# A change to a kernel

A Trainium2 kernel in Tile for eight cores. Each change is traced through the code before it is run; then its result is given, and at the end why.

## The inputs

From the reference program:

~~~python
kernel_name = 'mk_adj_preln_d2_adj_128_7e5ce6'
_drawn_inputs = setup_float32
def setup_float32(seed: int = 0):
    np.random.seed(seed)
    _w = jnp.asarray
    def _rec_inputs():
        import jax
        import jax.numpy as jnp
        _gk = jax.random.key(0)
        x = -0.000929 + 1 * jax.random.normal(jax.random.fold_in(_gk, 1), (3327, 128), jnp.float32)
        _w = (1.0 + jnp.arange(3327, dtype=jnp.float32)) ** -0.5
        _w = _w / _w.mean()
        _pij = jnp.clip(0.00120228 * _w[:, None] * _w[None, :], 0.0, 1.0)
        _a = jax.random.uniform(jax.random.fold_in(_gk, 2), (3327, 3327)) < _pij
        _a = jnp.logical_or(_a, jnp.eye(3327, dtype=bool))
        _af = _a.astype(jnp.float32)
        _af = _af * jax.random.uniform(jax.random.fold_in(_gk, 3), (3327, 3327), jnp.float32, 0.05, 1)
        adj = _af
        return x, adj
    x, adj = _rec_inputs()
    def _L0_gnn_setup():
        import jax, jax.numpy as jnp
        import numpy as np
        N = 8192
        F = 128
        key = jax.random.key(0)
        k1, k2, k3 = jax.random.split(key, 3)
        x = jax.random.normal(k1, (N, F), dtype=jnp.float32)
        adj = jax.random.uniform(k2, (N, N), dtype=jnp.float32)
        limit = float(np.sqrt(6.0 / (F + F)))
        weight = jax.random.uniform(k3, (F, F), dtype=jnp.float32, minval=-limit, maxval=limit)
        return {'x': x, 'adj': adj, 'weight': weight}
    _L0_gnn_all = _L0_gnn_setup()
    _L0_gnn_in = {k: v for k, v in _L0_gnn_all.items() if k in ('weight', )}
    del _L0_gnn_all
    def _L1_gnn_setup():
        import jax, jax.numpy as jnp
        import numpy as np
        N = 1024
        D = 128
        H = 8
        key = jax.random.key(0)
        ks = jax.random.split(key, 7)
        s = (D * H) ** (-0.5)
        return {'x': jax.random.normal(ks[0], (N, D), dtype=jnp.float32), 'spatial_encoding': jax.random.normal(ks[1], (N, N), dtype=jnp.float32), 'edge_encoding': jax.random.normal(ks[2], (N, N), dtype=jnp.float32), 'Wq': jax.random.normal(ks[3], (D * H, D), dtype=jnp.float32) * s, 'Wk': jax.random.normal(ks[4], (D * H, D), dtype=jnp.float32) * s, 'Wv': jax.random.normal(ks[5], (D * H, D), dtype=jnp.float32) * s, 'Wo': jax.random.normal(ks[6], (D, D * H), dtype=jnp.float32) * s}
    _L1_gnn_all = _L1_gnn_setup()
    _L1_gnn_in = {k: v for k, v in _L1_gnn_all.items() if k in ('Wq', 'Wk', 'Wv', 'Wo', )}
    del _L1_gnn_all
    return {
        "x": x,
        "adj": adj,
        "L0_gnn_weight": _L0_gnn_in["weight"],
        "L1_gnn_Wq": _L1_gnn_in["Wq"],
        "L1_gnn_Wk": _L1_gnn_in["Wk"],
        "L1_gnn_Wv": _L1_gnn_in["Wv"],
        "L1_gnn_Wo": _L1_gnn_in["Wo"],
    }
def setup_float32(seed=0):
    import zlib
    import numpy as np
    out = dict(_drawn_inputs(seed))
    spreads = {}
    factors = {'L1_gnn_Wq': 8.0, 'L1_gnn_Wk': 8.0, 'L1_gnn_Wv': 6.345, 'L1_gnn_Wo': 8.0}
    for name, (base, spread) in spreads.items():
        noise = np.random.default_rng([zlib.crc32(name.encode()), seed]).standard_normal(out[name].shape)
        drawn = base * np.exp(spread * noise) if base else spread * noise
        out[name] = jnp.asarray(drawn.astype(out[name].dtype))
    for name, factor in factors.items():
        out[name] = (out[name] * factor).astype(out[name].dtype)
    return out
def setup_inputs():
    return {k: jnp.asarray(v).astype(jnp.bfloat16) for k, v in setup_float32(0).items()}
~~~

## The kernel

This version passes the check below.

~~~python
from contextlib import ExitStack
import concourse.bass as bass
from concourse import mybir
from concourse.masks import make_identity
AF = mybir.ActivationFunctionType
ALU = mybir.AluOpType
AX = mybir.AxisListType
BF = mybir.dt.bfloat16
F32 = mybir.dt.float32
I32 = mybir.dt.int32
ET = mybir.EngineType
PSUM = bass.MemoryType.PSUM
N = 3327
NP = 3328
T = 26
HD = 16
SC = 128.0 ** -0.5
GROUPS = [list(range(8))]
LX = 3568
PIECES = [1, 1, 1, 1, 2, 2, 3, 3, 4, 4, 4]
S_MAX = 40.0
L_LO, L_HI = 1e-10, 1e30
def input_shard_spec():
    return {}
def rows(t):
    return 128 if t < T - 1 else 127
def kernel(tc, ins, outs):
    nc = tc.nc
    x, adj, w0 = ins["x"], ins["adj"], ins["L0_gnn_weight"]
    wq, wk, wv, wo = (ins["L1_gnn_W" + c] for c in "qkvo")
    out = outs[0]
    pid = nc.partition_id()
    row_m = pid * 416
    row_l = nc.s_assert_within(pid * 416 + 415 - (pid + 1) // 8, 0, N - 1)
    row_x = nc.s_assert_within(pid * 416 - (pid + 7) // 8, 0, N - 1)
    starts = [sum(PIECES[:k]) for k in range(len(PIECES))]
    e_dram = [nc.dram_tensor("e_dram%d" % k, [n, 128, NP], BF) for k, n in enumerate(PIECES)]
    def e_of(t):
        k = max(k for k in range(len(PIECES)) if starts[k] <= t)
        return e_dram[k][t - starts[k]]
    ctx = ExitStack()
    with ctx:
        const = ctx.enter_context(tc.tile_pool(name="const", bufs=1))
        ident = const.tile([128, 128], BF, name="ident")
        make_identity(nc, ident[:])
        identf = const.tile([128, 128], F32, name="identf")
        make_identity(nc, identf[:])
        epsc = const.tile([128, 1], F32, name="epsc")
        nc.vector.memset(epsc[:], -0.5)
        hmask = const.tile([128, HD], F32, name="hmask")
        nmask = const.tile([128, 1], F32, name="nmask")
        iz = const.tile([128, 384], BF, name="iz")
        izv = const.tile([128, 272], BF, name="izv")
        izo = const.tile([128, 272], BF, name="izo")
        qT = const.tile([128, LX], BF, name="qT")
        kT = const.tile([128, LX], BF, name="kT")
        gq = const.tile([128, 27, HD, 8], BF, name="gq")
        gk = const.tile([128, 27, HD, 8], BF, name="gk")
        gv = const.tile([128, 8, 417], BF, name="gv")
        wvT = const.tile([128, 8, 128], BF, name="wvT")
        xT = const.tile([128, 417], BF, name="xT")
        vsb = const.tile([128, HD, T, 9], BF, name="vsb")
        wot = const.tile([128, 8, 128], BF, name="wot")
        ohat = const.tile([128, 8, 417], BF, name="ohat")
        oT = const.tile([128, 417], BF, name="oT")
        xx = const.tile([105, 4, 128], F32, name="xx")
        esb = const.tile([128, T, 416], BF, name="esb")
        ex = const.tile([104, 8, 128], BF, name="ex")
        okc = const.tile([128, 12], F32, name="okc")
        ep = ctx.enter_context(tc.tile_pool(name="ep", bufs=4))
        e_tiles = {}
        def load_e(pr, t):
            e = ep.tile([128, NP], BF, name="e")
            nc.sync.dma_start(e[0:rows(t), :], e_of(t)[0:rows(t), :])
            e_tiles[pr, t] = e
        with tc.tile_pool(name="p0", bufs=1) as p0, tc.tile_pool(name="p0w", bufs=2) as p0w, \
                tc.tile_pool(name="ps0", bufs=6, space=PSUM) as ps0, \
                tc.tile_pool(name="ps1", bufs=2, space=PSUM) as ps1, \
                tc.manual_schedule(engines={ET.PE, ET.Activation, ET.DVE, ET.Pool}):
            adjw = p0.tile([105, 4, 4, 832], BF, name="adjw")
            nc.gpsimd.memset(adjw[:, 3, :, 831:832], 0.0)
            xw = p0.tile([105, 4, 128], BF, name="xw")
            for c in range(4):
                n = 832 if c < 3 else 831
                nc.sync.dma_start(adjw[0:103, c, :, 0:n], adj[bass.ds(row_m, 412), 832 * c:832 * c + n].rearrange("(p k) m -> p k m", k=4))
            for c in range(4):
                n, m0 = 832 if c < 3 else 831, 832 * c
                nc.scalar.dma_start(adjw[103:104, c, 0:3, 0:n], adj[bass.ds(row_m + 412, 3), m0:m0 + n].rearrange("(p k) m -> p k m", p=1))
                nc.scalar.dma_start(adjw[103:104, c, 3:4, 0:n], adj[bass.ds(row_l, 1), m0:m0 + n].rearrange("(p k) m -> p k m", p=1))
                nc.gpsimd.dma_start(adjw[104:105, c, :, 0:n], adj[bass.ds(row_x, 1), m0:m0 + n].unsqueeze(1).to_broadcast([1, 4, n]))
            nc.gpsimd.dma_start(xw[103:104, 0:3, :], x[bass.ds(row_m + 412, 3), :].rearrange("(p k) f -> p k f", p=1))
            nc.gpsimd.dma_start(xw[103:104, 3:4, :], x[bass.ds(row_l, 1), :].rearrange("(p k) f -> p k f", p=1))
            nc.gpsimd.dma_start(xw[104:105], x[bass.ds(row_x, 1), :].unsqueeze(1).to_broadcast([1, 4, 128]))
            nc.gpsimd.dma_start(xw[0:103], x[bass.ds(row_m, 412), :].rearrange("(p k) f -> p k f", k=4))
            wn = {}
            for nm, w in (("q", wq), ("k", wk), ("v", wv)):
                wn[nm] = p0.tile([128, 8, 128], BF, name="wn" + nm)
                nc.sync.dma_start(wn[nm][:], w[:, :].rearrange("(b p) f -> p b f", p=128))
            w0s = p0.tile([128, 128], BF, name="w0s")
            nc.sync.dma_start(w0s[:], w0[:, :])
            won = p0.tile([128, 128, 8], BF, name="won")
            nc.sync.dma_start(won[:], wo[:, :].rearrange("c (j h) -> c j h", h=8))
            nc.gpsimd.memset(iz[:], 0.0)
            nc.gpsimd.tensor_copy(iz[:, 128:256], ident[:])
            nc.gpsimd.tensor_copy(izv[:], iz[:, bass.ds(112 - 16 * pid, 272)])
            nc.gpsimd.tensor_copy(izo[:], iz[:, bass.ds(16 * pid, 272)])
            nc.gpsimd.memset(ex[96:104, :, :], 0.0)
            nc.gpsimd.memset(vsb[:, :, :, 8:9], 1.0)
            spin = p0.tile([128, 512], BF, name="spin")
            nc.vector.memset(spin[:], 1.0)
            pw = ps1.tile([128, 512], F32, name="pw", tag="a")
            for k in range(11):
                nc.tensor.matmul(pw[:], lhsT=spin[:, 0:128], rhs=spin[:], start=True, stop=True)
            nc.vector.tensor_reduce(hmask[:], identf[:].rearrange("p (i h) -> p i h", h=8), AX.X, ALU.add)
            nc.vector.tensor_scalar(nmask[:], identf[:, 127:128], -1.0, 1.0, ALU.mult, ALU.add)
            def pool_rsqrt(dst, src):
                nc.gpsimd.tensor_tensor(dst, src, epsc[0:105, :].to_broadcast([105, 4]), ALU.pow)
            def ln_stats(src):
                st = p0w.tile([105, 4, 6], F32, name="st")
                mv = p0w.tile([105, 4, 2], F32, name="mv")
                rs = p0w.tile([105, 4], F32, name="rs")
                for k in range(4):
                    nc.vector.bn_stats(st[:, k, :], src[:, k, :])
                for k in range(4):
                    nc.vector.bn_aggr(mv[:, k, :], st[:, k, :])
                nc.vector.tensor_scalar_add(mv[:, :, 1], mv[:, :, 1], 1e-5)
                pool_rsqrt(rs[:], mv[:, :, 1])
                return mv, rs
            def ln_apply(dst, src, mv, rs):
                for k in range(4):
                    nc.vector.tensor_scalar(dst[:, k, :], src[:, k, :], mv[:, k, 0:1], rs[:, k:k + 1], ALU.subtract, ALU.mult)
            dgp = p0.tile([105, 4, 4], F32, name="dgp")
            junk = p0.tile([105, 832], BF, name="junk")
            adjT = p0.tile([104, 32, 420], BF, name="adjT")
            pas = {}
            def degree(c):
                nc.vector.tensor_reduce(dgp[:, 0:2, c], adjw[:, c, 0:2, :], AX.X, ALU.add)
                for k in (2, 3):
                    nc.scalar.activation(junk[:], adjw[:, c, k, :], AF.Copy, accum_out=dgp[:, k, c:c + 1])
            def turn(v):
                pa = ps0.tile([104, 2, 4, 106], BF, name="pa", tag="tr")
                for u in (2 * v, 2 * v + 1):
                    for k in range(4):
                        nc.tensor.transpose(pa[:, u - 2 * v, k, 0:105], adjw[:, u // 8, k, 416 * (u // 4 % 2) + u % 4:416 * (u // 4 % 2) + 416:4], ident[0:105, 0:105])
                pas[v] = pa
            def keep(v, act=False):
                cp = nc.scalar.copy if act else nc.vector.tensor_copy
                cp(adjT[:, 2 * v:2 * v + 2, :].rearrange("m u (k p) -> m u k p", k=4), pas[v][:, :, :, 0:105])
            def expand(t2):
                pe = ps0.tile([128, 2, 4, 104], BF, name="pe", tag="tr")
                for t in (t2, t2 + 1):
                    for k in range(4):
                        a = 0
                        while a < 128:
                            c, o = divmod(128 * t + a, 832)
                            n = min(128 - a, 832 - o)
                            nc.tensor.transpose(pe[a:a + n, t - t2, k, :], adjw[0:104, c, k, o:o + n], ident[0:104, 0:104])
                            a += n
                nc.scalar.activation(esb[:, t2:t2 + 2, :].rearrange("m t (p k) -> m t k p", k=4), pe[:], AF.Exp, scale=2.0)
            def send(k0, k1):
                with tc.collective(replica_groups=GROUPS, shared_outs=[e_dram[k][:, :, :] for k in range(k0, k1)], sems=k1 - k0) as cc:
                    incs = []
                    for kk in range(k0, k1 + 1):
                        if kk < k1:
                            incs.append(sum(cc.remote_dma_broadcast_einops(
                                e_dram[kk][t].rearrange("p (r n) -> p r n", r=8), esb[:, starts[kk] + t, :],
                                remote_sem=cc.sems[kk - k0], repeat="R p n -> S p R n") for t in range(PIECES[kk])))
                        if kk > k0:
                            cc.wait_inc(cc.sems[kk - 1 - k0], incs[kk - 1 - k0], acquire=[e_dram[kk - 1][:, :, :]])
            hw = p0.tile([105, 4, 128], BF, name="hw")
            mv, rs = ln_stats(xw)
            degree(0)
            for v in range(4):
                turn(v)
            keep(0)
            keep(1, True)
            ln_apply(hw, xw, mv, rs)
            degree(1)
            for v in range(4, 8):
                turn(v)
            keep(4, True)
            degree(2)
            keep(2)
            keep(3)
            keep(7, True)
            for v in range(8, 12):
                turn(v)
            degree(3)
            dinw = p0.tile([105, 4], F32, name="dinw")
            nc.vector.tensor_reduce(dinw[:], dgp[:], AX.X, ALU.add)
            nc.vector.tensor_scalar_add(dinw[:], dinw[:], 1.0 + 1e-8)
            pool_rsqrt(dinw[:], dinw[:])
            keep(5)
            keep(6)
            keep(9, True)
            keep(11, True)
            for v in range(12, 16):
                turn(v)
            hsw = p0.tile([105, 4, 128], BF, name="hsw")
            for k in range(4):
                nc.vector.tensor_scalar(hsw[:, k, :], hw[:, k, :], 0.0, dinw[:, k:k + 1], ALU.max, ALU.mult)
            hsa = p0.tile([104, 8, 512], BF, name="hsa")
            with tc.collective(replica_groups=GROUPS, shared_outs=[hsa[:]], sems=1) as cc:
                (recv,) = cc.sems
                inc = cc.remote_dma_broadcast_einops(hsa[:], hsw[0:104].rearrange("p k f -> p (k f)"), remote_sem=recv, repeat="R p f -> S p R f")
                cc.wait_inc(recv, inc, acquire=[hsa[:]])
            for v in (8, 10, 12, 14):
                keep(v)
            for v in (13, 15):
                keep(v, True)
            for t2 in range(0, 2, 2):
                expand(t2)
            send(0, 2)
            wT = {}
            for nm in "qkv":
                pz = ps0.tile([128, 8, 128], BF, name="pz", tag="tr")
                for b in range(8):
                    nc.tensor.transpose(pz[:, b, :], wn[nm][:, b, :], ident[:])
                wT[nm] = wvT if nm == "v" else p0.tile([128, 8, 128], BF, name="wT" + nm)
                nc.vector.tensor_copy(wT[nm][:], pz[:].rearrange("f b q -> f (b q)").rearrange("f (j h) -> f h j", h=8))
            pz = ps0.tile([128, 8, 128], BF, name="pz", tag="tr")
            for h in range(8):
                nc.tensor.transpose(pz[:, h, :], won[:, :, h], ident[:])
            nc.vector.tensor_copy(wot[:], pz[:])
            for t2 in range(2, 10, 2):
                expand(t2)
            pag = ps1.tile([128, 420], F32, name="pag", tag="a")
            for k in range(4):
                nc.tensor.matmul(pag[:, 105 * k:105 * k + 105], lhsT=hsw[:, k, :], rhs=ident[0:105, 0:105],
                                 start=(k == 0), stop=False, skip_group_check=True)
            for u in range(32):
                nc.tensor.matmul(pag[:], lhsT=hsa[:, u // 4, 128 * (u % 4):128 * (u % 4) + 128], rhs=adjT[:, u, :], start=False, stop=(u == 31), skip_group_check=True)
            agT = p0.tile([128, 420], BF, name="agT")
            nc.vector.tensor_copy(agT[:], pag[:])
            po = ps1.tile([105, 4, 128], F32, name="po", tag="a")
            for k in range(4):
                nc.tensor.matmul(po[:, k, :], lhsT=agT[:, 105 * k:105 * k + 105], rhs=w0s[:], start=True, stop=True)
            for k in range(4):
                nc.scalar.activation(xx[:, k, :], po[:, k, :], AF.Relu, scale=dinw[:, k:k + 1])
            for k in range(4):
                nc.vector.tensor_add(xx[:, k, :], xx[:, k, :], xw[:, k, :])
            h2 = p0.tile([105, 4, 128], BF, name="h2")
            mv, rs = ln_stats(xx)
            ln_apply(h2, xx, mv, rs)
            for t2 in range(10, T, 2):
                expand(t2)
            for t in range(2):
                load_e(0, t)
            send(2, len(PIECES))
            ph = ps1.tile([128, 4, 106], BF, name="ph", tag="a")
            for k in range(4):
                nc.tensor.transpose(ph[:, k, 0:105], h2[:, k, :], ident[0:105, 0:105])
            nc.vector.tensor_scalar_max(xT[:, 1:417].rearrange("f (p k) -> f k p", k=4), ph[:, :, 0:104], 0.0)
            nc.vector.tensor_scalar_max(xT[:, 0:1], ph[:, 0, 104:105], 0.0)
            def project(nm, g, acts):
                pl = ps1.tile([128, 8, HD], F32, name="pl", tag="a")
                for h in range(8):
                    pg = ps0.tile([128, 417], F32, name="pg", tag="tr")
                    nc.tensor.matmul(pg[:], lhsT=wT[nm][:, h, :], rhs=xT[:], start=True, stop=True)
                    cp = nc.scalar.copy if h in acts else nc.vector.tensor_copy
                    cp(g[:, 0:26, :, h].rearrange("j t i -> j i t"), pg[:, 0:416].rearrange("j (i t) -> j i t", i=HD))
                for h in range(8):
                    nc.tensor.matmul(pl[:, h, :], lhsT=wT[nm][:, h, :], rhs=xT[:, 26:417:26], start=True, stop=True)
                nc.vector.tensor_copy(g[:, 26, :, :].rearrange("j i h -> j h i"), pl[:])
            def lay(g, dst, cp):
                for t0 in range(0, 27, 8):
                    n = min(8, 27 - t0)
                    pt = ps0.tile([128, 8, 128], BF, name="pt", tag="tr")
                    for t in range(n):
                        nc.tensor.transpose(pt[:, t, :], g[:, t0 + t, :, :].rearrange("j i h -> j (i h)"), ident[:])
                    cp(dst[:, bass.ds(16 * pid + 128 * t0, 128 * n)], pt[:, 0:n, :].rearrange("p t n -> p (t n)"))
            project("k", gk, (1, 3, 5, 7))
            project("q", gq, (1, 3))
            lay(gk, kT, nc.scalar.copy)
            lay(gq, qT, nc.vector.tensor_copy)
        NU = 13
        with tc.tile_pool(name="kp", bufs=4) as kp, \
                tc.tile_pool(name="pp", bufs=8) as pp, tc.tile_pool(name="rp", bufs=2) as rp, \
                tc.tile_pool(name="pss", bufs=2, space=PSUM) as pss, \
                tc.tile_pool(name="psa", bufs=1, space=PSUM) as psa, \
                tc.manual_schedule(engines={ET.PE, ET.Activation, ET.DVE}):
            units = [(h, c) for c in range(6) for h in range(2)] + [None]
            total = T * NU
            LAG = 3
            NG = (total + 2) // 3
            state = {}
            def emit_qk(pr, g):
                kz = state["kz", pr]
                us = [(u // NU, u % NU) for u in range(3 * g, min(3 * g + 3, total))]
                s = pss.tile([128, 3, 512], F32, name="s")
                for j, (t, u) in enumerate(us):
                    for h in range(2):
                        i = 2 * pr + h
                        lo = 128 - i
                        lhsT = kz[h][:, lo + 128 * t:lo + 128 * t + 128]
                        if units[u] is None:
                            nc.tensor.matmul(s[:, j, 256 * h:256 * h + 256], lhsT=lhsT, rhs=qT[:, lo + 3072:lo + 3328],
                                             start=(h == 0), stop=True, skip_group_check=True)
                        elif units[u][0] == h:
                            c = units[u][1]
                            nc.tensor.matmul(s[:, j, :], lhsT=lhsT, rhs=qT[:, lo + 512 * c:lo + 512 * c + 512], start=True, stop=True)
                p = pp.tile([128, 3, 512], BF, name="p")
                nc.scalar.activation(p[:, 0:len(us), :], s[:, 0:len(us), :], AF.Exp, scale=SC)
                return us, p
            def emit_mul(pr, us, p):
                j = 0
                while j < len(us):
                    t, u = us[j]
                    m = rows(t)
                    if (pr, t) not in e_tiles:
                        load_e(pr, t)
                    e = e_tiles[pr, t]
                    if units[u] is None:
                        pv = p[0:m, j, :].rearrange("p (h n) -> p h n", h=2)
                        nc.vector.tensor_mul(pv, pv, e[0:m, 3072:3328].unsqueeze(1).to_broadcast([m, 2, 256]))
                        j += 1
                    else:
                        h, c = units[u]
                        n = 2 if h == 0 and j + 1 < len(us) else 1
                        if n == 2:
                            nc.vector.tensor_mul(p[0:m, j:j + 2, :], p[0:m, j:j + 2, :],
                                                 e[0:m, 512 * c:512 * c + 512].unsqueeze(1).to_broadcast([m, 2, 512]))
                        else:
                            nc.vector.tensor_mul(p[0:m, j, :], p[0:m, j, :], e[0:m, 512 * c:512 * c + 512])
                        j += n
            def emit_av(pr, us, p):
                if ("acc", pr) not in state:
                    state["acc", pr] = psa.tile([128, 2, T, 9], F32, name="acc", tag="acc")
                acc = state["acc", pr]
                for j, (t, u) in enumerate(us):
                    m = rows(t)
                    if units[u] is None:
                        subs = [(h, 24 + b, 256 * h + 128 * b) for h in range(2) for b in range(2)]
                    else:
                        subs = [(units[u][0], 4 * units[u][1] + b, 128 * b) for b in range(4)]
                    for h, tn, off in subs:
                        nc.tensor.matmul(acc[:, h, tn, :], lhsT=p[0:m, j, off:off + 128], rhs=vsb[0:m, 2 * pr + h, t, :],
                                         start=(t == 0 and u == 0 and off == 0), stop=(t == T - 1), skip_group_check=True)
            def value(h):
                pg = psa.tile([128, 417], F32, name="pgv", tag="misc" if h % 2 else "acc")
                nc.tensor.matmul(pg[:], lhsT=wvT[:, h, :], rhs=xT[:], start=True, stop=True)
                nc.vector.tensor_copy(gv[:, h, :], pg[:])
            def rotate_v(i):
                pv = psa.tile([128, 8, T], F32, name="pv", tag="misc")
                nc.tensor.matmul(pv[:], lhsT=izv[:, 144 - i:272 - i], rhs=gv[:, :, 26 * i:26 * i + 26], start=True, stop=False)
                nc.tensor.matmul(pv[:], lhsT=izv[:, 16 - i:144 - i], rhs=gv[:, :, 26 * i + 1:26 * i + 27], start=False, stop=True)
                nc.vector.tensor_copy(vsb[:, i, :, 0:8].rearrange("p t h -> p h t"), pv[:])
            def mask_k(pr, a, b):
                for h in range(2):
                    lo = 128 - 2 * pr - h
                    nc.vector.tensor_scalar_mul(state["kz", pr][h][:, lo + a:lo + b], kT[:, lo + a:lo + b],
                                                hmask[:, 2 * pr + h:2 * pr + h + 1])
            def make_k(pr):
                state["kz", pr] = [kp.tile([128, LX], BF, name="kz") for h in range(2)]
            def take(pr):
                acc = state["acc", pr]
                if pr < HD // 2 - 1:
                    a = rp.tile([128, 2, T, 9], F32, name="a")
                    nc.vector.tensor_copy(a[:], acc[:])
                    state["acc", pr] = a
            def finish(pr):
                acc = state["acc", pr]
                rl = rp.tile([128, 2, T], F32, name="rl")
                nc.vector.reciprocal(rl[:], acc[:, :, :, 8])
                nc.vector.tensor_mul(rl[:, :, T - 1], rl[:, :, T - 1], nmask[:].to_broadcast([128, 2]))
                ob = rp.tile([128, 2, 8, T], BF, name="ob")
                for h in range(2):
                    nc.vector.tensor_mul(ob[:, h].rearrange("p h t -> p t h"), acc[:, h, :, 0:8],
                                         rl[:, h, :].unsqueeze(2).to_broadcast([128, T, 8]))
                state["ob", pr] = ob
            def unrotate(pr):
                ob = state["ob", pr]
                pr_t = psa.tile([128, 8, 53], F32, name="prot", tag="misc")
                for h in range(2):
                    i = 2 * pr + h
                    nc.tensor.matmul(pr_t[:, :, 26 * h:26 * h + 26], lhsT=izo[:, i:i + 128], rhs=ob[:, h],
                                     start=(h == 0), stop=False, skip_group_check=True)
                    nc.tensor.matmul(pr_t[:, :, 26 * h + 1:26 * h + 27], lhsT=izo[:, 128 + i:256 + i], rhs=ob[:, h],
                                     start=False, stop=True, skip_group_check=True)
                w = 52 * pr
                if pr == 0:
                    nc.vector.tensor_copy(ohat[:, :, 0:53], pr_t[:])
                else:
                    nc.vector.tensor_copy(ohat[:, :, w + 1:w + 53], pr_t[:, :, 1:53])
                    nc.vector.tensor_add(ohat[:, :, w], ohat[:, :, w], pr_t[:, :, 0])
            def out_proj(pr):
                a, b = 52 * pr, 52 * pr + (52 if pr < HD // 2 - 1 else 53)
                pj = psa.tile([128, 53], F32, name="pj", tag="misc")
                for h in range(8):
                    nc.tensor.matmul(pj[:, 0:b - a], lhsT=wot[:, h, :], rhs=ohat[:, h, a:b], start=(h == 0), stop=(h == 7))
                nc.vector.tensor_copy(oT[:, a:b], pj[:, 0:b - a])
            pend = []
            for pr in range(HD // 2):
                if pr == 0:
                    make_k(0)
                    mask_k(0, 0, 512)
                for g in range(NG):
                    us, p = emit_qk(pr, g)
                    pend.append((pr, g, us, p))
                    if pr == 0 and 1 <= g < 5:
                        for h in (2 * g - 2, 2 * g - 1):
                            value(h)
                    if pr == 0 and g == 5:
                        rotate_v(0)
                        rotate_v(1)
                    lag = LAG if pr else max(LAG, min(6, 11 - g // 2))
                    while len(pend) > lag or (pend[0][0] < pr and g >= 1):
                        a = pend.pop(0)
                        emit_av(a[0], a[2], a[3])
                        if a[1] == NG - 1:
                            take(a[0])
                    emit_mul(pr, us, p)
                    if pr > 0 and g == 3:
                        finish(pr - 1)
                    if pr == 0 and g in (6, 7, 8):
                        mask_k(0, 512 + 1024 * (g - 6), min(NP, 1536 + 1024 * (g - 6)))
                    if pr == 0 and g >= 14 and g % 6 == 2 and 2 + (g - 14) // 6 < HD:
                        rotate_v(2 + (g - 14) // 6)
                    if pr < HD // 2 - 1 and g == 79:
                        make_k(pr + 1)
                    if pr < HD // 2 - 1 and g >= 80 and g % 4 == 0 and g < 80 + 4 * 4:
                        mask_k(pr + 1, 208 * (g - 80), 208 * (g - 80) + 832)
                    if pr > 0 and g == 12:
                        unrotate(pr - 1)
                    if pr > 0 and g == 18:
                        out_proj(pr - 1)
            for a in pend:
                emit_av(a[0], a[2], a[3])
            finish(HD // 2 - 1)
            unrotate(HD // 2 - 1)
            out_proj(HD // 2 - 1)
        with tc.tile_pool(name="p2", bufs=1) as p2, tc.tile_pool(name="ps2", bufs=1, space=PSUM) as ps2:
            pf = ps2.tile([104, 4, 128], BF, name="pf")
            pe = ps2.tile([1, 128], BF, name="pe")
            for k in range(4):
                nc.tensor.transpose(pf[:, k, :], oT[:, 1 + k:417:4], ident[:])
            nc.tensor.transpose(pe[:], oT[:, 0:1], ident[:])
            fin = p2.tile([104, 512], BF, name="fin")
            nc.vector.tensor_add(fin[:], pf[:].rearrange("p k c -> p (k c)"), xx[0:104].rearrange("p k c -> p (k c)"))
            exl = p2.tile([1, 128], BF, name="exl")
            nc.vector.tensor_copy(exl[:], pe[:])
            every = p2.tile([104, 8, 512], BF, name="every")
            with tc.collective(replica_groups=GROUPS, shared_outs=[every[:], ex[103:104, :, :]], sems=1) as cc:
                (recv,) = cc.sems
                inc = cc.remote_dma_broadcast_einops(every[:], fin[:], remote_sem=recv, repeat="R p f -> S p R f")
                inc += cc.remote_dma_broadcast_einops(ex[103:104, :, :], exl[:], remote_sem=recv, repeat="R p f -> S p R f")
                cc.wait_inc(recv, inc, acquire=[every[:], ex[103:104, :, :]])
            nc.vector.tensor_add(every[96:104, 0:7, 384:512], every[96:104, 0:7, 384:512], ex[96:104, 1:8, :])
            late = out[0:2912, :].rearrange("(r p k) f -> p r (k f)", p=104, k=4)
            nc.sync.dma_start(late[0:96], every[0:96, 0:7, :])
            nc.sync.dma_start(late[96:104], every[96:104, 0:7, :])
            nc.scalar.dma_start(out[2912:3324, :].rearrange("(p k) f -> p (k f)", k=4), every[0:103, 7, :])
            nc.scalar.dma_start(out[3324:N, :].rearrange("(p k) f -> p (k f)", p=1), every[103:104, 7, 0:384])
~~~

## The check

Each version is built for the chip and then run in the instruction-level simulator with its race detector on. The run must end, and the outputs must be finite and agree with the reference within bounds. A version can fail by a data race, a semaphore race, a deadlock, NaN or inf, wrong values, a read of memory that it has not written, or a refusal by the build. The simulator fills memory that was never written with NaN and refuses most reads of bytes that still belong to an earlier tile. Tile gives a tile its slot at its first write; tiles of one tag take their slots in the order in which the code first writes them, while other ready work may be reordered; a deadlock over slots is found when the kernel is built.

## Change 1, to the kernel above

~~~diff
--- before.py
+++ after.py
@@ -75,23 +75,20 @@
             e_tiles[pr, t] = e
         with tc.tile_pool(name="p0", bufs=1) as p0, tc.tile_pool(name="p0w", bufs=2) as p0w, \
                 tc.tile_pool(name="ps0", bufs=6, space=PSUM) as ps0, \
-                tc.tile_pool(name="ps1", bufs=2, space=PSUM) as ps1, \
+                tc.tile_pool(name="ps1", bufs=1, space=PSUM) as ps1, \
                 tc.manual_schedule(engines={ET.PE, ET.Activation, ET.DVE, ET.Pool}):
-            adjw = p0.tile([105, 4, 4, 832], BF, name="adjw")
-            nc.gpsimd.memset(adjw[:, 3, :, 831:832], 0.0)
+            adjw = p0.tile([105, 4, NP], BF, name="adjw")
+            nc.gpsimd.memset(adjw[:, :, N:NP], 0.0)
             xw = p0.tile([105, 4, 128], BF, name="xw")
-            for c in range(4):
-                n = 832 if c < 3 else 831
-                nc.sync.dma_start(adjw[0:103, c, :, 0:n], adj[bass.ds(row_m, 412), 832 * c:832 * c + n].rearrange("(p k) m -> p k m", k=4))
-            for c in range(4):
-                n, m0 = 832 if c < 3 else 831, 832 * c
-                nc.scalar.dma_start(adjw[103:104, c, 0:3, 0:n], adj[bass.ds(row_m + 412, 3), m0:m0 + n].rearrange("(p k) m -> p k m", p=1))
-                nc.scalar.dma_start(adjw[103:104, c, 3:4, 0:n], adj[bass.ds(row_l, 1), m0:m0 + n].rearrange("(p k) m -> p k m", p=1))
-                nc.gpsimd.dma_start(adjw[104:105, c, :, 0:n], adj[bass.ds(row_x, 1), m0:m0 + n].unsqueeze(1).to_broadcast([1, 4, n]))
+            for k in range(4):
+                nc.sync.dma_start(adjw[0:103, k, 0:N], adj[bass.ds(row_m, 412), :].rearrange("(p k) m -> p k m", k=4)[:, k, :])
+            nc.scalar.dma_start(adjw[103:104, 0:3, 0:N], adj[bass.ds(row_m + 412, 3), :].rearrange("(p k) m -> p k m", p=1))
+            nc.scalar.dma_start(adjw[103:104, 3:4, 0:N], adj[bass.ds(row_l, 1), :].rearrange("(p k) m -> p k m", p=1))
+            nc.gpsimd.dma_start(adjw[104:105, :, 0:N], adj[bass.ds(row_x, 1), :].unsqueeze(1).to_broadcast([1, 4, N]))
+            nc.scalar.dma_start(xw[0:103], x[bass.ds(row_m, 412), :].rearrange("(p k) f -> p k f", k=4))
             nc.gpsimd.dma_start(xw[103:104, 0:3, :], x[bass.ds(row_m + 412, 3), :].rearrange("(p k) f -> p k f", p=1))
             nc.gpsimd.dma_start(xw[103:104, 3:4, :], x[bass.ds(row_l, 1), :].rearrange("(p k) f -> p k f", p=1))
             nc.gpsimd.dma_start(xw[104:105], x[bass.ds(row_x, 1), :].unsqueeze(1).to_broadcast([1, 4, 128]))
-            nc.gpsimd.dma_start(xw[0:103], x[bass.ds(row_m, 412), :].rearrange("(p k) f -> p k f", k=4))
             wn = {}
             for nm, w in (("q", wq), ("k", wk), ("v", wv)):
                 wn[nm] = p0.tile([128, 8, 128], BF, name="wn" + nm)
@@ -108,9 +105,11 @@
             nc.gpsimd.memset(vsb[:, :, :, 8:9], 1.0)
             spin = p0.tile([128, 512], BF, name="spin")
             nc.vector.memset(spin[:], 1.0)
-            pw = ps1.tile([128, 512], F32, name="pw", tag="a")
-            for k in range(11):
-                nc.tensor.matmul(pw[:], lhsT=spin[:, 0:128], rhs=spin[:], start=True, stop=True)
+            pw = ps1.tile([128, 512], F32, name="pw", tag="w")
+            def warm(n):
+                for k in range(n):
+                    nc.tensor.matmul(pw[:], lhsT=spin[:, 0:128], rhs=spin[:], start=True, stop=True)
+            warm(11)
             nc.vector.tensor_reduce(hmask[:], identf[:].rearrange("p (i h) -> p i h", h=8), AX.X, ALU.add)
             nc.vector.tensor_scalar(nmask[:], identf[:, 127:128], -1.0, 1.0, ALU.mult, ALU.add)
             def pool_rsqrt(dst, src):
@@ -129,33 +128,28 @@
             def ln_apply(dst, src, mv, rs):
                 for k in range(4):
                     nc.vector.tensor_scalar(dst[:, k, :], src[:, k, :], mv[:, k, 0:1], rs[:, k:k + 1], ALU.subtract, ALU.mult)
-            dgp = p0.tile([105, 4, 4], F32, name="dgp")
-            junk = p0.tile([105, 832], BF, name="junk")
+            CD = 1472
+            dgp = p0.tile([105, 2, 4], F32, name="dgp")
+            junk = p0.tile([105, NP - CD], BF, name="junk")
             adjT = p0.tile([104, 32, 420], BF, name="adjT")
             pas = {}
-            def degree(c):
-                nc.vector.tensor_reduce(dgp[:, 0:2, c], adjw[:, c, 0:2, :], AX.X, ALU.add)
-                for k in (2, 3):
-                    nc.scalar.activation(junk[:], adjw[:, c, k, :], AF.Copy, accum_out=dgp[:, k, c:c + 1])
-            def turn(v):
-                pa = ps0.tile([104, 2, 4, 106], BF, name="pa", tag="tr")
-                for u in (2 * v, 2 * v + 1):
-                    for k in range(4):
-                        nc.tensor.transpose(pa[:, u - 2 * v, k, 0:105], adjw[:, u // 8, k, 416 * (u // 4 % 2) + u % 4:416 * (u // 4 % 2) + 416:4], ident[0:105, 0:105])
-                pas[v] = pa
-            def keep(v, act=False):
+            def degree(k):
+                nc.vector.tensor_reduce(dgp[:, 0, k:k + 1], adjw[:, k, 0:CD], AX.X, ALU.add)
+                nc.scalar.activation(junk[:], adjw[:, k, CD:NP], AF.Copy, accum_out=dgp[:, 1, k:k + 1])
+            def turn(k, v):
+                pa = ps0.tile([104, 8, 106], BF, name="pa", tag="tr")
+                for u in range(8):
+                    R, j = 2 * v + u // 4, u % 4
+                    nc.tensor.transpose(pa[:, u, 0:105], adjw[:, k, 416 * R + j:416 * R + 416:4], ident[0:105, 0:105])
+                pas[k, v] = pa
+            def keep(k, v, act=False):
                 cp = nc.scalar.copy if act else nc.vector.tensor_copy
-                cp(adjT[:, 2 * v:2 * v + 2, :].rearrange("m u (k p) -> m u k p", k=4), pas[v][:, :, :, 0:105])
+                cp(adjT[:, 8 * v:8 * v + 8, 105 * k:105 * k + 105], pas[k, v][:, :, 0:105])
             def expand(t2):
                 pe = ps0.tile([128, 2, 4, 104], BF, name="pe", tag="tr")
                 for t in (t2, t2 + 1):
                     for k in range(4):
-                        a = 0
-                        while a < 128:
-                            c, o = divmod(128 * t + a, 832)
-                            n = min(128 - a, 832 - o)
-                            nc.tensor.transpose(pe[a:a + n, t - t2, k, :], adjw[0:104, c, k, o:o + n], ident[0:104, 0:104])
-                            a += n
+                        nc.tensor.transpose(pe[:, t - t2, k, :], adjw[0:104, k, 128 * t:128 * t + 128], ident[0:104, 0:104])
                 nc.scalar.activation(esb[:, t2:t2 + 2, :].rearrange("m t (p k) -> m t k p", k=4), pe[:], AF.Exp, scale=2.0)
             def send(k0, k1):
                 with tc.collective(replica_groups=GROUPS, shared_outs=[e_dram[k][:, :, :] for k in range(k0, k1)], sems=k1 - k0) as cc:
@@ -167,47 +161,33 @@
                                 remote_sem=cc.sems[kk - k0], repeat="R p n -> S p R n") for t in range(PIECES[kk])))
                         if kk > k0:
                             cc.wait_inc(cc.sems[kk - 1 - k0], incs[kk - 1 - k0], acquire=[e_dram[kk - 1][:, :, :]])
+            def degree_scale():
+                nc.vector.tensor_add(dinw[:], dgp[:, 0, :], dgp[:, 1, :])
+                nc.vector.tensor_scalar_add(dinw[:], dinw[:], 1.0 + 1e-8)
+                pool_rsqrt(dinw[:], dinw[:])
             hw = p0.tile([105, 4, 128], BF, name="hw")
-            mv, rs = ln_stats(xw)
-            degree(0)
-            for v in range(4):
-                turn(v)
-            keep(0)
-            keep(1, True)
-            ln_apply(hw, xw, mv, rs)
-            degree(1)
-            for v in range(4, 8):
-                turn(v)
-            keep(4, True)
-            degree(2)
-            keep(2)
-            keep(3)
-            keep(7, True)
-            for v in range(8, 12):
-                turn(v)
-            degree(3)
+            hsw = p0.tile([105, 4, 128], BF, name="hsw")
             dinw = p0.tile([105, 4], F32, name="dinw")
-            nc.vector.tensor_reduce(dinw[:], dgp[:], AX.X, ALU.add)
-            nc.vector.tensor_scalar_add(dinw[:], dinw[:], 1.0 + 1e-8)
-            pool_rsqrt(dinw[:], dinw[:])
-            keep(5)
-            keep(6)
-            keep(9, True)
-            keep(11, True)
-            for v in range(12, 16):
-                turn(v)
-            hsw = p0.tile([105, 4, 128], BF, name="hsw")
-            for k in range(4):
-                nc.vector.tensor_scalar(hsw[:, k, :], hw[:, k, :], 0.0, dinw[:, k:k + 1], ALU.max, ALU.mult)
+            for k in range(4):
+                degree(k)
+                if k == 1:
+                    mv, rs = ln_stats(xw)
+                if k == 3:
+                    degree_scale()
+                for v in range(4):
+                    turn(k, v)
+                if k == 2:
+                    ln_apply(hw, xw, mv, rs)
+                for v in range(4):
+                    if (k, v) == (3, 2):
+                        for i in range(4):
+                            nc.vector.tensor_scalar(hsw[:, i, :], hw[:, i, :], 0.0, dinw[:, i:i + 1], ALU.max, ALU.mult)
+                    keep(k, v, v == 1 or (v == 3 and k >= 1))
             hsa = p0.tile([104, 8, 512], BF, name="hsa")
             with tc.collective(replica_groups=GROUPS, shared_outs=[hsa[:]], sems=1) as cc:
                 (recv,) = cc.sems
                 inc = cc.remote_dma_broadcast_einops(hsa[:], hsw[0:104].rearrange("p k f -> p (k f)"), remote_sem=recv, repeat="R p f -> S p R f")
                 cc.wait_inc(recv, inc, acquire=[hsa[:]])
-            for v in (8, 10, 12, 14):
-                keep(v)
-            for v in (13, 15):
-                keep(v, True)
             for t2 in range(0, 2, 2):
                 expand(t2)
             send(0, 2)
@@ -247,6 +227,7 @@
             for t in range(2):
                 load_e(0, t)
             send(2, len(PIECES))
+            warm(3)
             ph = ps1.tile([128, 4, 106], BF, name="ph", tag="a")
             for k in range(4):
                 nc.tensor.transpose(ph[:, k, 0:105], h2[:, k, :], ident[0:105, 0:105])
@@ -269,13 +250,14 @@
                     for t in range(n):
                         nc.tensor.transpose(pt[:, t, :], g[:, t0 + t, :, :].rearrange("j i h -> j (i h)"), ident[:])
                     cp(dst[:, bass.ds(16 * pid + 128 * t0, 128 * n)], pt[:, 0:n, :].rearrange("p t n -> p (t n)"))
+            warm(4)
             project("k", gk, (1, 3, 5, 7))
-            project("q", gq, (1, 3))
+            project("q", gq, (1, 3, 5))
             lay(gk, kT, nc.scalar.copy)
             lay(gq, qT, nc.vector.tensor_copy)
         NU = 13
         with tc.tile_pool(name="kp", bufs=4) as kp, \
-                tc.tile_pool(name="pp", bufs=8) as pp, tc.tile_pool(name="rp", bufs=2) as rp, \
+                tc.tile_pool(name="pp", bufs=11) as pp, tc.tile_pool(name="rp", bufs=2) as rp, \
                 tc.tile_pool(name="pss", bufs=2, space=PSUM) as pss, \
                 tc.tile_pool(name="psa", bufs=1, space=PSUM) as psa, \
                 tc.manual_schedule(engines={ET.PE, ET.Activation, ET.DVE}):
@@ -397,13 +379,11 @@
                 for g in range(NG):
                     us, p = emit_qk(pr, g)
                     pend.append((pr, g, us, p))
-                    if pr == 0 and 1 <= g < 5:
-                        for h in (2 * g - 2, 2 * g - 1):
-                            value(h)
-                    if pr == 0 and g == 5:
-                        rotate_v(0)
-                        rotate_v(1)
-                    lag = LAG if pr else max(LAG, min(6, 11 - g // 2))
+                    if pr == 0 and g < 8:
+                        value(g)
+                    if pr == 0 and g in (8, 9):
+                        rotate_v(g - 8)
+                    lag = LAG if pr else max(LAG, min(9, 14 - g // 2))
                     while len(pend) > lag or (pend[0][0] < pr and g >= 1):
                         a = pend.pop(0)
                         emit_av(a[0], a[2], a[3])
@@ -412,10 +392,10 @@
                     emit_mul(pr, us, p)
                     if pr > 0 and g == 3:
                         finish(pr - 1)
-                    if pr == 0 and g in (6, 7, 8):
-                        mask_k(0, 512 + 1024 * (g - 6), min(NP, 1536 + 1024 * (g - 6)))
-                    if pr == 0 and g >= 14 and g % 6 == 2 and 2 + (g - 14) // 6 < HD:
-                        rotate_v(2 + (g - 14) // 6)
+                    if pr == 0 and g in (10, 12, 14):
+                        mask_k(0, 512 * g // 2 - 2048, min(NP, 512 * g // 2 - 1024))
+                    if pr == 0 and g >= 20 and g % 4 == 0 and 2 + (g - 20) // 4 < HD:
+                        rotate_v(2 + (g - 20) // 4)
                     if pr < HD // 2 - 1 and g == 79:
                         make_k(pr + 1)
                     if pr < HD // 2 - 1 and g >= 80 and g % 4 == 0 and g < 80 + 4 * 4:
~~~

### Trace

1. The diff, in order.
 - `ps1`: `bufs` goes from 2 to 1, with tags "a" and "w".
 - `adjw` becomes `[105, 4, NP]`, with a new memset and new loads. The main `xw` load moves to the scalar queue.
 - `pw` takes tag "w", and `warm(n)` is called with 11, 3 and 4.
 - `degree`, `dgp` and `junk` are split at `CD = 1472`. `turn`, `keep` and `expand` are re-indexed. `degree_scale` and the loop over `k` are new.
 - `project("q")` moves head 5 to the scalar engine.
 - `pp` gets 11 buffers.
 - In the attention loop, `value`, `rotate_v`, `lag` and `mask_k` move to other values of `g`.

2. PSUM in the first phase: `ps0` has 6 banks, and `ps1` has one bank per tag, so 2; the total is 8. Can one "a" slot deadlock? Its users are `pag`, `po`, `ph` and two `pl`. `agT` is copied from `pag` before the `po` matmuls, which need `agT` anyway. The Relu reads of `po`, the `ph` reads and the first `pl` copy each precede the next user in code. `pw` holds its own bank and is never read, and repeated `start=True` matmuls from one engine only overwrite it. No cycle.

3. The loads: `adjw[0:103, k, 0:N]` takes rows `row_m + 4p + k`. Partition 103 gets three rows plus `row_l`, and partition 104 gets `row_x` four times. Column 3327 gets `memset(adjw[:, :, N:NP], 0.0)` on all 105 partitions. Every byte is written, and the memset is disjoint from the loads.

4. Transposes: `turn(k, v)` reads columns `416*R + j` with step 4, which is 104 values from 105 partitions, into `pa[:, u, 0:105]`. The tile is 8·106·2 = 1696 B, within one bank. The Trainium skill, on PSUM, states that an odd-length 2-byte transpose zeroes the next half-word. Each 106-element pitch starts on 4 bytes, so that half-word is the unused pad. `keep` writes `adjT[:, 8*v + u, 105*k + p]`. With R = 2v + u//4 and j = u%4, the index is 4R + j, which matches `hsa[:, u // 4, 128 * (u % 4):...]`. First trip, (0,0), gives indices 0..7; last, (3,3), gives 24..31. This agrees.

5. `ps0` slots: the four `turn` calls of each `k` precede its four `keep` calls. `turn(1,2)` is the seventh tile and needs a slot released by one of the `keep(0, v)` calls, which are all earlier in code. `expand` writes all 128 partitions of `pe` with 104 values for each (t, k), in 1664 B, and the Exp reads exactly that.

6. Degree: DVE sums 1472 columns and the scalar engine sums 1856, together 3328. Both outputs are fp32, and `degree_scale` adds the two halves for all four `k`, after `degree(3)`. `dinw` is created before the call. `ln_stats` at `k == 1` precedes `ln_apply` at `k == 2`, and `hsw` is filled in trip (3,2), before the collective reads it. Nothing is missing.

7. Space in the first phase, in bytes with 32-byte padding: const 83296, `ep` 26624, `p0` 84000, `p0w` 320. The sum is 194240, against about 208 KiB, so it fits. In the second phase `kp` is 28544, `pp` 33792 and `rp` about 6 KB, which is less than `p0`.

8. Is `vsb` ready for the first `emit_av`? For `pr == 0`, `lag` is `max(3, min(9, 14 - g // 2))`, so 9 through g = 11. The first pop comes at g = 9, when `pend` holds 10. `value(0..7)` runs at g = 0..7 and `rotate_v(0)`, `rotate_v(1)` at g = 8, 9, both placed before the pop. The last "acc" user among the values is `value(6)`, before `acc` is first written at g = 9. The remaining rotations run at g = 20, 24, ..., 72 for i = 2..15, inside NG = 113 and before `pr` = 1. At most 10 `p` tiles are live, within 11 slots. This closes.

9. `mask_k` for `pr == 0`: the line is `mask_k(0, 512 * g // 2 - 2048, min(NP, 512 * g // 2 - 1024))`, at `g in (10, 12, 14)`. Python evaluates `512 * g // 2` from the left, as 256·g.
 - g = 10: 2560, so [512, 1536).
 - g = 12: 3072, so [1024, 2048).
 - g = 14: 3584, so [1536, 2560).
 The initial call gives [0, 512). The removed calls at g = 6, 7, 8 gave [512, 1536), [1536, 2560), [2560, 3328). Consecutive windows now advance by 512, not 1024, and nothing covers [2560, 3328).

10. Does anything else write those columns of the first two `kz` tiles? `make_k(0)` only creates them. The later calls at g = 80..92 are `mask_k(pr + 1, ...)`, into the `kz` of `pr` = 1. No other line writes `kz`. The overlaps in step 9 are same-value rewrites and do no harm.

11. Who reads them? `lhsT = kz[h][:, lo + 128 * t:lo + 128 * t + 128]`. For t = 4 the first unit is 52, at g = 17, so columns 512 upward are written in time by g = 10. For t = 19 the columns are lo + 2432 to lo + 2560, still written. For t = 20 the first unit is 260, at g = 86 (units 258, 259, 260), and it reads from lo + 2560 to lo + 2688. For h = 0, lo = 128, so columns 2688..2815 of `kz` are read unwritten. Tiles t = 20..25 all lie in the hole.

12. What lies in those bytes? `kp` opens after `p0` has closed, so the space may hold bytes of old `p0` tiles; on the sizes in step 7, `adjw` would lie at the start of that space if it is reused in order. The printed lines do not fix the addresses. Reused bytes bring a refused read, and untouched bytes an unwritten read. Either way the matmul at g = 86 reads bytes its tile never received.

13. Remaining places: for `pr` ≥ 1 the windows `208 * (g - 80)` at g = 80, 84, 88, 92 give 0, 832, 1664, 2496 up to 3328, complete. `project("q")` with head 5 on the scalar engine only changes the copying engine.

14. Weighing: the restructured load, transposes, single-slot `ps1` and longer lag all hold. The one fault is the mask window stride, which leaves columns 2560..3327 of both `kz` tiles of `pr` = 0 unwritten. It is certain on every schedule, since no write exists, and is met in the first pass at t = 20. The forecast is a read of unwritten or stale tile memory, with NaN as the less likely label.

Verdict before the run: it reads memory that it has not written, or goes out of bounds (chance of passing: 2 in 100).

### Result

The version read memory that it had not written, or went out of bounds.

~~~text
concourse.bass_interp.WorkerFailure: Worker process crashed during simulation: 2 (exit code 1), 3 (exit code 1), 4 (exit code 1), 5 (exit code 1), 6 (exit code 1), 7 (exit code 1), 8 (exit code 1)
Worker 2 raised RuntimeError: Attempt to read data for sbuf tensor kz_906 (id: 55) accessed memory that's potentially conflicting with
- adjw_195 (line 80, id: 28)
(The other workers' errors are in this exception's `raised`, and on stderr.)
~~~

## Trying a fix

Step 9 found this fault, and step 12 foresaw its form. `kz_906` is the `kz` tile read where `mask_k` never wrote, and `adjw_195` is the tile whose old bytes lie there. The windows must advance by 1024 over 512..3328.

~~~diff
--- before.py
+++ after.py
@@ -394,5 +394,5 @@
                         finish(pr - 1)
                     if pr == 0 and g in (10, 12, 14):
-                        mask_k(0, 512 * g // 2 - 2048, min(NP, 512 * g // 2 - 1024))
+                        mask_k(0, 512 * g - 4608, min(NP, 512 * g - 3584))
                     if pr == 0 and g >= 20 and g % 4 == 0 and 2 + (g - 20) // 4 < HD:
                         rotate_v(2 + (g - 20) // 4)
~~~

At g = 10, 12 and 14 the windows become [512, 1536), [1536, 2560) and [2560, 3328), which join the initial [0, 512) without gap or overlap. Their first readers are t = 4 at g = 17, t = 12 at g = 52 and t = 20 at g = 86, all later. No tile or byte is added. What remains is a fault that the crash hid in later passes, in the longer lag or the final exchange, and the trace shows none. Chance of passing: 93 in 100.

The patched version passed the check.

The run confirms the three new windows and, in the simulator, that no later fault was hidden behind the refused read; the patched version was not run on a chip. The patch cures the fault: every key column that the first pass reads now has a writer. It adds no order except that the reads of those columns now wait for their writes, and it gives up nothing of the change, since the calls stay at g = 10, 12 and 14.

## Why change 1 failed

The rule that decides the case is the checker's: most reads of bytes that still belong to an earlier tile are refused, this one among them, and more order between instructions could not have supplied a write that the program lacks. Before the change, `512 + 1024 * (g - 6)` stepped by the width of its window.

On a chip (not run) the matmuls would take leftover bytes as keys for tiles t = 20 to 25, so by the code the first two rows of heads would come out wrong.

The trace in hindsight. Steps 9 to 11 decided it: the halved stride, the missing writer and the read at g = 86 all recount correctly.

Two steps contain false numbers. Step 7's "const 83296" leaves `gv` and `ohat` unpadded at 6672 each; with the stated 32-byte padding they take 6688, so const is 83328 and the sum 194272, still below about 208 KiB. Step 14's "columns 2560..3327 of both `kz` tiles" omits `lo`: the unwritten columns are 2688..3455 for h = 0 and 2687..3454 for h = 1, as step 11's own read implies.

Step 12 left the addresses open and named `adjw` as a likely occupant; the message confirms it. The patched version's pass supports the closings of steps 2 to 8 in the simulator.

To carry over. When a change moves chunked writes to new loop trips and rewrites the window formula, evaluate both ends at every trip with the language's operator order. Then check that the windows leave no gap and reach the last column that is read.
